# A change to a kernel

A Trainium2 kernel in raw Bass. Each change is traced through the code before it is run; then its result is given, and at the end why.

## The inputs

From the reference program:

~~~python
kernel_name = 'mk_gnn_resnorm_d4_gnn_r32_91e878'
~~~

The reference program's inputs, by name, type and shape:

~~~text
x: float32 [3125, 128]
src: int32 [53125]
dst: int32 [53125]
edge_attr_16: float32 [53125, 16]
edge_type_8: int32 [53125]
L0_gnn_node_proj_w: float32 [128, 128]
L0_gnn_node_proj_b: float32 [128]
L0_gnn_edge_W: float32 [2, 8, 128, 128]
L0_gnn_edge_b: float32 [2, 8, 128]
L0_gnn_gru_wih: float32 [2, 384, 128]
L0_gnn_gru_whh: float32 [2, 384, 128]
L0_gnn_gru_bih: float32 [2, 384]
L0_gnn_gru_bhh: float32 [2, 384]
L0_gnn_out_w: float32 [128, 128]
L0_gnn_out_b: float32 [128]
L1_gnn_W1: float32 [8, 128, 128]
L1_gnn_root1: float32 [128, 128]
L1_gnn_b1: float32 [128]
L1_gnn_W2: float32 [8, 128, 128]
L1_gnn_root2: float32 [128, 128]
L1_gnn_b2: float32 [128]
L1_gnn_W3: float32 [8, 128, 128]
L1_gnn_root3: float32 [128, 128]
L1_gnn_b3: float32 [128]
L1_gnn_res_w: float32 [128, 128]
L1_gnn_res_b: float32 [128]
L2_gnn_W: float32 [128, 128]
L2_gnn_b: float32 [128]
L3_gnn_W1: float32 [160, 128]
L3_gnn_b1: float32 [128]
L3_gnn_W2: float32 [128, 128]
L3_gnn_b2: float32 [128]
~~~

## The kernel

This version passes the check below. Parts that the changes do not touch are left out, as marked.

~~~python
from contextlib import ExitStack
import numpy as np
import concourse.bass as bass
from concourse import mybir
F32 = mybir.dt.float32
I32 = mybir.dt.int32
U8 = mybir.dt.uint8
ALU = mybir.AluOpType
ACT = mybir.ActivationFunctionType
AX = mybir.AxisListType
ds = bass.ds
P = 128
NODES = 3125
EDGES = 53125
NB = 26
NP = NB * P
TB = 25
NV = TB * P
BS = 126
NU = TB * BS
CB = 4
CH = CB * BS
NCH = -(-TB // CB)
SLOTS = 4
T = 8
A = 16
TC = T + A
G = 8
GE = G * P
NG = -(-EDGES // GE)
NT = NG * G
SUB = 4
PASSES = NG // SUB
AHEAD = 2
NONE = 8191
EPS = 1e-5
assert NG % SUB == 0 and NODES <= NU <= NV and NODES + P <= NP
SPAN = 512
# ... lines 39 to 44 stand in the diff
NW = -(-NODES // WD)
NWP = TB * (BS // WD)
HALF = NWP // 2
# ... lines 48 to 50 left out
RECORD_COLS = 4 * P + 4
FAR_CODE = 32767
RECS = NQ * P
RS, DS, SS, XS, NS = 8, 4, 4, 4, 3
GT = 5
# ... lines 56 to 64 left out
W_AT = {n: i * P for i, n in enumerate(W_NAMES)}
B_NAMES = (["proj"] + [f"{s}{l}_{g}" for l in range(2) for s in ("bih", "bhh") for g in "rzn"]
# ... lines 67 to 73 stand in the diff
    def did(self, ins):
        ins.then_inc(self.sem, 1)
        self.j += 1
    def settle(self):
        self.eng.wait_ge(self.sem, self.base + self.j)
    def do(self, ins):
        self.did(ins)
        self.settle()
    def enter(self, it, step):
        self.start, self.step, self.base, self.j = self.base + self.j, step, self.base + self.j + it * step, 0
    def leave(self, passes):
        assert self.j == self.step, self.j
        self.base, self.j = self.start + passes * self.step, 0
# ... lines 87 to 96 left out
def graph_kernel(nc, xT_d, dst_rows_d, dst_d, src_d, typ_d, mark_d, w_d, b_d, iota_d, out_d):
    with ExitStack() as ctx:
# ... lines 99 to 101 left out
        def q(name):
            if name not in sems:
                sems[name] = ctx.enter_context(nc.semaphore(name))
            return sems[name]
        def after(eng, name, run, count):
            eng.wait_ge(q(name), TOTALS[name] * (run - FIRST_RUN.get(name, 0)) + count)
# ... lines 108 to 110 left out
        def all_stored(eng, k):
            for b in range(TB - SLOTS, TB):
                stored(eng, k, b)
        def slot_wait(eng, name, slots, run, n, i, each=16):
# ... lines 115 to 119 left out
        x1_d = nc.dram_tensor("chunks", (RECS + 1, RECORD_COLS), F32).ap()
        srow_d = nc.dram_tensor("lanes_of_slots", (NTILE, P), U8).ap()
        lists_d = nc.dram_tensor("lists", (2, TB, NWP), F32).ap()
        inv_d = nc.dram_tensor("inverse_counts", (T, NU), F32).ap()
        inv_rows = inv_d.rearrange("t (n one) -> (t n) one", one=1)
        ps = ctx.enter_context(nc.psum_tensor("ps", [P, 8, 512], F32))
        w = sb("w", [P, len(W_NAMES) * P])
        bias = sb("bias", [P, len(B_NAMES)])
        iota = sb("iota", [P, 512])
# ... lines 129 to 131 left out
        acc = sb("acc", [P, NP])
        nodes = sb("nodes", [P, NP])
        tmp = sb("tmp", [P, 8, 512])
        src_lo = sb("src_lo", [P, NT])
        src_sb = sb("src_sb", [P, NT + G])
        stat = sb("stat", [P, 2, TB])
        flags = sb("flags", [P, 5])
        far_flag = sb("far_flag", [P, 1], I32)
        bad_f = sb("bad_f", [P, 1])
        bad_flag = sb("bad_flag", [P, 1], I32)
        bad_code = sb("bad_code", [P, 1])
# ... lines 143 to 145 left out
        deg = sb("deg", [P, 4, TB])
        dinv = sb("dinv", [P, TB])
# ... lines 148 to 154 stand in the diff
            valid = one("valid", [P, NT])
            payload = one("payload", [P, NT])
            base_f = one("base_f", [P, NG])
            base_i = one("base_i", [P, NG], I32)
            base_diag = one("base_diag", [NG, 2 * NG])
            first = one("first", [NG, 2])
# ... lines 161 to 167 stand in the diff
            sb1h = one("sb1h", [P, 2, TB * (G + 1)])
            sb_seen = one("sb_seen", [P, 2, TB * (G + 1)])
            sb_go = one("sb_go", [P, TB * (G + 1)])
            rank_prod = one("rank_prod", [P, TB * G])
            rank_f = one("rank_f", [P, 2, G])
            rank_i = one("rank_i", [P, 4, G], I32)
            slot_lane = one("slot_lane", [P, SUB, G])
            slot_col = one("slot_col", [P, SUB, G])
        with ExitStack() as slot_buffers:
# ... lines 177 to 183 left out
            deg_part = kept("deg_part", [P, NQ])
            with ExitStack() as layer_buffers:
# ... lines 186 to 190 left out
                xs = two("xs", [P, XS, RECORD_COLS])
# ... lines 192 to 195 left out
            with ExitStack() as gcn_buffers:
                def three(name, shape, dt=F32):
                    return gcn_buffers.enter_context(nc.sbuf_tensor(name, shape, dt))
                yrows = three("yrows", [P, TB, P])
                gmsg = three("gmsg", [P, MSLOTS, GT, P])
                ghot = three("ghot", [P, 3, GT, BS])
                gcn_lo = three("gcn_lo", [P, NTILE])
# ... lines 203 to 209 stand in the diff
                    return general_buffers.enter_context(nc.sbuf_tensor(name, shape, dt))
                gen_dst = four("gen_dst", [P, NT], I32)
# ... lines 212 to 224 left out
                gen_flat = four("gen_flat", [P, SLOTS * 1024])
        spaces = msg[:].rearrange("p s t d -> p (s t d)")
# ... lines 227 to 234 stand in the diff
        spare = agg_rows[:].rearrange("p a b -> p (a b)")
        dummy = rec[0:1, RS - 1, :]
        lst = dhot[:].rearrange("p a b -> p (a b)")
        pay_i, src1_i, code_i = [spare[:, i * 512:i * 512 + NTILE].bitcast(I32) for i in range(3)]
        none_f = spare[:, 3 * 512:3 * 512 + NTILE]
# ... lines 240 to 243 left out
        (cell_n, seen, before_w, chunk0, chunk1, cells, starts, origin, ends) = [
            lst[0:TB, i * 160:i * 160 + NWP] for i in range(9)]
        chunk0_i, chunk1_i, chunk0_s, chunk1_s = [lst[0:TB, i * 160:i * 160 + NWP].bitcast(I32) for i in range(9, 13)]
        col640, ends_max = lst[0:TB, 13 * 160:13 * 160 + 1], lst[0:TB, 13 * 160 + 1:13 * 160 + 2]
        def wt(name, n=1):
            return w[:, W_AT[name]:W_AT[name] + n * P]
# ... lines 250 to 261 left out
        def block_of(buf, b):
            return buf[:, b * BS:(b + 1) * BS]
        def in_chunk(buf, c, b):
            return buf[:, (b - c * CB) * BS:(b - c * CB + 1) * BS]
        def by_group(buf, cols):
            return buf.rearrange("p (k c) -> p k c", c=cols)
# ... lines 268 to 280 left out
        ROW_BANKS = {1: (3, 7), 2: (4, 5), 3: (3, 7), 4: (3, 7)}
# ... lines 282 to 287 stand in the diff
            tiles_at, turns_at = [[] for _ in range(NGG)], [[] for _ in range(NGG)]
# ... lines 289 to 297 left out
        def _(eng):
            eng.dma_start(bias[:], b_d).then_inc(q("loaded_x"), 16)
# ... lines 300 to 306 stand in the diff
            def table_stores(k, staged):
# ... lines 308 to 321 left out
            def layer(k):
                for i in range(NQ):
                    after(eng, "x1_evac", k, i + 1)
# ... lines 325 to 331 stand in the diff
                    if k >= 2 and i == 0:
# ... lines 333 to 338 left out
                    if k == 1 and i == 12 * QS:
                        eng.wait_ge(q("lists_stored"), 32)
                        eng.dma_start(pos_all, lists_d[0].partition_broadcast(P)).then_inc(q("lists_loaded"), 16)
# ... lines 342 to 348 stand in the diff
                        inv_load(gi)
# ... lines 350 to 361 left out
            table_stores(0, flat)
# ... lines 363 to 375 stand in the diff
            eng.wait_ge(q("lanes_stored"), 16)
            for s in range(NS - 1):
                lanes_load(1, s)
            for k in range(1, 5):
                if k == 2:
                    eng.wait_ge(q("inv_stored"), 16)
                layer(k)
            for c in range(NCH):
                n = len(blocks_of(c))
                eng.wait_ge(q("gcn_rows"), c + 1)
                eng.dma_start(gcn_table_d[c * CH:c * CH + width(c), :].rearrange("(b p) d -> p b d", p=BS),
                              yrows[0:BS, c * CB:c * CB + n, :]).then_inc(q("gcn_stored"), 16)
            for g in range(NG):
                if g >= SUB:
                    eng.wait_ge(q("attr_prod"), g - SUB + 1)
                eng.dma_start(amark[:, g % SUB, :], mark_d[:, g * G * TC:(g + 1) * G * TC])\
                   .then_inc(q(f"mark_loaded_{g % SUB}"), 16)
# ... lines 393 to 400 left out
        def _(eng):
# ... lines 402 to 429 left out
            eng.wait_ge(q("idx_staged"), NG + AHEAD)
            eng.wait_ge(q("far_known"), 1)
            with eng.If(eng.value_load(far_flag[0:1, 0:1], min_val=0, max_val=1) > 0):
                with eng.Fori(0, NG) as g:
                    eng.wait_ge(q("far_free"), g + 1)
                    eng.tensor_copy(idx_buf[:, 0, :], row_idx[:, ds(g * G, G)]).then_inc(q("far_idx"), 1)
# ... lines 436 to 440 left out
            for i in range(NQ):
                if i >= XS:
                    slot_wait(eng, "x1_stored", XS, 1, NQ, i - XS)
                eng.tensor_copy(xs[:, i % XS, 4 * P:RECORD_COLS], code[:, 4 * i:4 * i + 4]).then_inc(q("code_put"), 1)
            eng.wait_ge(q("dummy_stored"), 16)
            eng.wait_ge(q("idx_ready"), 2)
            for k in range(1, 5):
                for i in range(NQ - XS, NQ):
                    slot_wait(eng, "x1_stored", XS, k, NQ, i)
# ... lines 450 to 457 left out
            for g in range(NGG):
# ... lines 459 to 465 stand in the diff
        def _(eng):
            mm = eng.matmul
            def table(k, weight, source, c):
                for b in blocks_of(c):
                    p = b % 2
                    if b >= 2:
                        after(eng, "tab_act", k, b - 1)
                        after(eng, "tab_dve", k, b - 1)
                    mm(ps[0:BS, 2 * p, :], block_of(source, b), wt(weight, T)[:, 0:512], start=True, stop=True)
# ... lines 475 to 518 stand in the diff
                        with eng.Fori(0, TB) as b:
                            step = g * TB + b
                            eng.wait_ge(q("far_gathered"), (g + 1) * (16 * G))
                            eng.wait_ge(q("far_onehot"), step + 1)
# ... lines 523 to 529 stand in the diff
                with bad(eng):
# ... lines 531 to 554 left out
            def gru(l, c):
# ... lines 556 to 561 left out
                mm(bank(6, c), wt(f"wih{l}_n"), chunk(acc, c), start=True, stop=True).then_inc(q("gru_mm"), 1)
# ... lines 563 to 569 left out
            def turn_rows(k, c):
                if c >= 2:
                    after(eng, "rows_kept", k, c - 1)
                for b in blocks_of(c):
                    j = b - c * CB
                    last = mm(ps[0:BS, ROW_BANKS[k][c % 2], j * P:(j + 1) * P], block_of(feed(k), b), wt("ident"),
                              start=True, stop=True)
# ... lines 577 to 584 stand in the diff
                        mm(ps[0:TB, 6, 0:NWP], wb("before", TB, TB), cells, start=True, stop=True)\
                            .then_inc(q("starts_mm"), 1)
                    if k == 1 and i == 11 * QS:
                        eng.wait_ge(q("flags_known"), 1)
                        mm(ps[:, 6, 256:261], wt("ones"), flags[:], start=True, stop=True).then_inc(q("flags_mm"), 1)
# ... lines 590 to 656 left out
                    eng.sem_inc(q("summed"), SUB)
# ... lines 658 to 707 left out
            for c in range(NCH):
                if c >= 2:
                    eng.wait_ge(q("res_used"), c - 1)
                mm(bank(6 + c % 2, c), wt("res"), chunk(x, c), start=True, stop=True).then_inc(q("res_mm"), 1)
# ... lines 712 to 724 left out
            for i in range(NCH + 1):
                if i < NCH:
                    ln_spread(1, i, 6 + i % 2)
                if i >= 1:
# ... lines 729 to 732 left out
                    for b in blocks_of(c):
                        j = b - c * CB
# ... lines 735 to 741 stand in the diff
            for c in range(NCH):
# ... lines 743 to 759 left out
            for g in range(NGG):
# ... lines 761 to 770 stand in the diff
                    eng.wait_ge(q("attr_lane"), a + 1)
# ... lines 772 to 817 left out
        def _(eng):
            act = nc.scalar.activation
            st = Steps(eng, q("act_steps"))
            def table(k, c, staged):
                for b in blocks_of(c) if 0 <= c < NCH else ():
# ... lines 823 to 826 left out
                    act(staged[0:BS, s * 1024:s * 1024 + 512], ps[0:BS, 2 * (b % 2), :], ACT.Copy)\
                        .then_inc(q("tab_act"), 1)
            def stage(g, s):
# ... lines 830 to 855 stand in the diff
                act(hrow[0:BS, c * CB:c * CB + n, :].rearrange("p a b -> p (a b)"), ps[0:BS, ROW_BANKS[k][c % 2], 0:n * P],
                    ACT.Copy).then_inc(q("rows_kept"), 1)
            def layer(k):
                for i in range(NQ):
                    after(eng, "stage1_mm", k, i + 1)
                    if i >= XS:
                        slot_wait(eng, "x1_stored", XS, k, NQ, i - XS)
                    act(xs[:, i % XS, 0:4 * P], ps[:, STAGE1_BANKS[i % 3], :], ACT.Copy).then_inc(q("x1_evac"), 1)
                def keep_sums(gi):
# ... lines 865 to 869 left out
                    else:
                        act(out, got, ACT.Identity, bias=bs(f"b{k - 2}")).then_inc(q("acc_evac"), 1)
                if k == 1:
                    eng.wait_ge(q("inv_stored"), 16)
# ... lines 874 to 943 left out
            away = tmp[:, 2:6, :].rearrange("p a b -> p (a b)")
            for a in range(NG):
# ... lines 946 to 948 left out
                for t in range(G):
                    last = act(half[:, t * P:(t + 1) * P], iota[:, 0:P], ACT.Abs, scale=-1.0,
                               bias=src_lo[:, a * G + t:a * G + t + 1])
# ... lines 952 to 954 left out
                act(alane[:, a % 2, :, :].rearrange("p a b -> p (a b)"), half, ACT.Relu, scale=-1.0,
                    bias=wt("ones")[:, 0:1]).then_inc(q("attr_lane"), 1)
# ... lines 957 to 971 left out
        def _(eng):
            vec = nc.vector
            st = Steps(eng, q("dve_steps"))
            fst = Steps(eng, q("far_dve_steps"))
            gst = Steps(eng, q("general_dve_steps"))
            def over_tiles(buf, n):
                return buf.unsqueeze(2).to_broadcast([buf.shape[0], buf.shape[1], n])
            def over_lanes(row, n):
# ... lines 980 to 986 stand in the diff
                st.settle()
# ... lines 988 to 1013 left out
            def edge_data():
# ... lines 1015 to 1020 left out
                st.did(vec.memset(typ_f[:, NT:], 0.0))
# ... lines 1022 to 1035 stand in the diff
                st.did(vec.tensor_copy(base_i[:], ps[:, 7, 0:NG]))
                st.did(vec.tensor_copy(rank_prod[:, 0:NG], ps[:, 7, NG:2 * NG]))
                st.settle()
                st.do(vec.tensor_tensor(by_group(dst_lo[:, 0:NT], G), by_group(dst, G), over_tiles(base_f[:], G),
                                        ALU.subtract))
                vec.engine_nop().then_inc(q("rows_ready"), 1)
# ... lines 1042 to 1049 stand in the diff
                st.did(vec.tensor_reduce(flags[0:NG, 1:2], falls, AX.X, ALU.max))
                st.did(vec.tensor_reduce(flags[:, 2:3], rank_prod[:, 64:64 + NG - 1], AX.X, ALU.max))
# ... lines 1052 to 1054 left out
            def table(k, c, staged):
                for b in blocks_of(c) if 0 <= c < NCH else ():
# ... lines 1057 to 1060 left out
                    vec.tensor_copy(staged[0:BS, s * 1024 + 512:(s + 1) * 1024], ps[0:BS, 2 * (b % 2) + 1, :])\
                       .then_inc(q("tab_dve"), 1)
            def first_loop():
                def spread(g, s):
# ... lines 1065 to 1067 left out
                    last.then_inc(q("onehot"), 1)
                eng.sem_inc(q("added"), 1)
                eng.sem_inc(q("counted"), 1)
# ... lines 1071 to 1077 stand in the diff
                        base = eng.value_load(base_i[0:1, ds(g, 1)], min_val=0, max_val=NP - P)
                        own = sb1h[:, s % 2, :].rearrange("p (b t) -> p b t", t=G + 1)
                        seen_before = sb_seen[:, (s + 1) % 2, :].rearrange("p (b t) -> p b t", t=G + 1)
                        eng.wait_ge(q("count_mm"), g + (SUB - 1))
# ... lines 1082 to 1084 left out
                        st.settle()
                        vec.tensor_tensor_scan(sb_seen[:, s % 2, :], sb_go[:], sb1h[:, s % 2, :], 0.0, ALU.mult, ALU.add)\
# ... lines 1087 to 1093 stand in the diff
                        prod = rank_prod[:].rearrange("p (b t) -> p b t", t=G)
                        st.do(vec.tensor_tensor(prod, own[:, :, 1:G + 1],
# ... lines 1096 to 1100 left out
                        st.did(vec.tensor_scalar(rank_i[:, 2, :], rank_i[:, 0, :], 9, None, ALU.arith_shift_right))
# ... lines 1102 to 1110 stand in the diff
                        for t in range(G):
                            last = vec.tensor_scalar(lane1h[:, s % 2, t, :], iota[:, 0:P], slot_lane[:, s, t:t + 1],
                                                     payload[:, ds(g * G + t, 1)], ALU.is_equal, ALU.mult)
                        last.then_inc(q("lane_ready"), 1)
                        eng.wait_ge(q("summed"), g + (1 + SUB))
                        eng.wait_ge(q("added"), g + 1)
                        vec.tensor_tensor(acc[:, ds(base, P)], acc[:, ds(base, P)], ps[:, s % 2, 0:P], ALU.add)\
# ... lines 1118 to 1127 stand in the diff
            def far():
                eng.wait_ge(q("far_known"), 1)
                with eng.If(eng.value_load(far_flag[0:1, 0:1], min_val=0, max_val=1) > 0):
                    eng.sem_inc(q("far_free"), 1)
                    with eng.Fori(0, NG) as g:
                        tiles = ds(g * G, G)
                        with eng.Fori(0, TB) as b:
# ... lines 1135 to 1141 stand in the diff
                            fst.settle()
                            fst.do(vec.scalar_tensor_tensor(out=far_lo[:], in0=iota[:, ds(b, 1)].to_broadcast([P, G]),
# ... lines 1144 to 1155 left out
            def general(k):
                weighted = 2 <= k < GCN
                with bad(eng):
# ... lines 1159 to 1180 left out
                    with eng.Fori(0, NG) as g:
                        tiles = ds(g * G, G)
# ... lines 1183 to 1219 left out
            def slots():
                eng.wait_ge(q("placed"), NG + 2)
                st.do(vec.tensor_copy(pay_i, ps[:, 7, 0:NTILE]))
# ... lines 1223 to 1232 stand in the diff
                st.settle()
                st.did(vec.tensor_scalar(gcn_idx[:], gcn_idx[:], float(NU - 1), None, ALU.min))
                vec.tensor_tensor(code[:], code[:], none_f, ALU.add).then_inc(q("code_ready"), 1)
# ... lines 1236 to 1254 left out
            def place_cells():
# ... lines 1256 to 1259 left out
                st.did(vec.tensor_tensor(origin, chunk0, starts, ALU.subtract))
# ... lines 1261 to 1273 stand in the diff
                vec.tensor_copy(bad_flag[:], bad_f[:]).then_inc(q("bad_known"), 1)
                st.settle()
            def list_half(i):
                cols = slice(i * HALF, (i + 1) * HALF)
# ... lines 1278 to 1283 left out
                st.do(vec.tensor_reduce(idx_f, org_all[:, :, cols].rearrange("p s v -> p v s"), AX.X, ALU.add))
# ... lines 1285 to 1292 stand in the diff
                              21: invert_counts}}.get(k, {})
                for i in range(NQ):
# ... lines 1295 to 1301 left out
                    vec.tensor_scalar(shot[0:BS, i % SS, :], srow[0:BS, s_ % NS, (i % QS) * SPAN:(i % QS + 1) * SPAN],
                                      lane_no1[0:BS], None, ALU.is_equal).then_inc(q("shot"), 1)
# ... lines 1304 to 1326 left out
            def scale_sums(k, i):
# ... lines 1328 to 1332 left out
                after(eng, "win_mm", k, tri_of(i)[-1] + 1)
# ... lines 1334 to 1340 stand in the diff
                vec.tensor_scalar(deg[0:BS, 0, :], deg[0:BS, 0, :], 1.0, None, ALU.max).then_inc(q("degree"), 1)
# ... lines 1342 to 1366 left out
            def ln_keep(r, c, bank_no):
                after(eng, "ln_sq", r, c + 1)
                vec.tensor_copy(chunk(acc, c), bank(bank_no, c)).then_inc(q("ln_kept"), 1)
# ... lines 1370 to 1413 left out
            for i in range(NCH + 1):
                if i < NCH:
                    st.do(vec.scalar_tensor_tensor(out=chunk(h, i), in0=chunk(acc, i), scalar=0.0, in1=chunk(res, i),
                                                   op0=ALU.max, op1=ALU.add))
                    vec.tensor_tensor(chunk(acc, i), chunk(h, i), chunk(x, i), ALU.add).then_inc(q("ln_in"), 1)
# ... lines 1419 to 1421 left out
            for i in range(NCH + 1):
                if i < NCH:
                    ln_apply(1, i, 6 + i % 2)
                if i >= 1:
# ... lines 1426 to 1428 left out
                    vec.tensor_tensor(yrows[0:BS, c * CB:c * CB + n, :], by_group(ps[0:BS, 4 + c % 2, 0:n * P], P),
                                      over_tiles(dinv[0:BS, c * CB:c * CB + n], P), ALU.mult).then_inc(q("gcn_rows"), 1)
# ... lines 1431 to 1441 left out
            attr_at, turn_at = attr_plan()
# ... lines 1443 to 1449 stand in the diff
                attrs = by_group(amark[:, a % SUB, :], TC)[:, :, T:TC]
# ... lines 1451 to 1456 left out
                last.then_inc(q("attr_prod"), 1)
            def attr_sums():
                eng.wait_ge(q("attr_mm"), NG)
                vec.tensor_tensor(by_group(by_src[0:BS, :], A), by_group(ps[0:BS, 7, 0:TB * A], A),
                                  over_tiles(deg[0:BS, 3, :], A), ALU.mult).then_inc(q("by_src_ready"), 1)
            def keep_turned(c):
                eng.wait_ge(q("turn_mm"), c + 1)
                vec.tensor_copy(chunk(nodes, c)[SRC_ROWS], ps[SRC_ROWS, 7, 0:width(c)]).then_inc(q("turn_used"), 1)
            turned = 0
            for g in range(NGG):
# ... lines 1467 to 1473 stand in the diff
                    attr(a)
# ... lines 1475 to 1513 left out
def _layout(v):
    f32 = np.float32
    def tiles(a, fill):
# ... lines 1517 to 1523 left out
    cols = {"proj": v["L0_gnn_node_proj_b"], "out": v["L0_gnn_out_b"], "res": v["L1_gnn_res_b"],
# ... lines 1525 to 1572 left out
~~~

## The check

Each version is built for the chip and then run in the instruction-level simulator with its race detector on. The run must end, and the outputs must be finite and agree with the reference within bounds. A version can fail by a data race, a semaphore race, a deadlock, NaN or inf, wrong values, a read of memory that it has not written, or a refusal by the build. The simulator fills memory that was never written with NaN and refuses most reads of bytes that still belong to an earlier tile. The race detector takes semaphore waits and drains, with what follows from them, as order. Queue order serves between TensorE's matmuls and transposes, except in the row-tile case below; on another engine it does not order a compute instruction's write after an earlier compute instruction's read, whatever the distance. It also counts as data races, when nothing orders them, two engines on one PSUM bank and 32-partition quadrant, reads included; two matmuls from different row tiles of one tiling mode into one bank and quadrant; and two Pool instructions in which different Q7 cores both read or both write the same 16 partitions, the cores being counted from each operand's start partition. A wait on an engine's compute instruction covers its earlier compute instructions. Most reads of SBUF or PSUM bytes last written under another tensor's name are refused, padding included.

## Change 1, to the kernel above

~~~diff
--- before.py
+++ after.py
@@ -39,6 +39,9 @@
 QS = 5
 NQ = TB * QS
 NTILE = NQ * 4
+QCOLS = 4 * TB
+NEAR = 3 * QCOLS
+SEGMENTS = ((0, 5), (5, 8), (8, PASSES))
 CAP = QS * SPAN
 WD = 21
 WT = WD * T
@@ -67,7 +70,9 @@
            + [f"both{l}_{g}" for l in range(2) for g in "rz"]
            + ["out", "res", "b0", "b1", "b2", "gcn", "mlp1", "mlp2", "eps"])
 B_AT = {n: i for i, n in enumerate(B_NAMES)}
-DST_ROWS, SRC_ROWS, SB_ROWS = slice(32, 32 + TC), slice(64, 64 + A), slice(64, 64 + TB)
+DST_ROWS, SRC_ROWS, SB_ROWS = slice(96, 96 + TC), slice(32, 32 + A), slice(64, 64 + TB)
+TYPE_ROWS, COUNT_ROWS = slice(96, 96 + T), slice(64, 96 + TC)
+MC, MT = 32 + TC, 32
 class Steps:
     def __init__(self, eng, sem):
         self.eng, self.sem, self.base, self.j = eng, sem, 0, 0
@@ -148,7 +153,7 @@
         with ExitStack() as loop_buffers:
             def one(name, shape, dt=F32):
                 return loop_buffers.enter_context(nc.sbuf_tensor(name, shape, dt))
-            big = one("big", [P, 2, 4096])
+            big = one("big", [P, 2, G * NEAR])
             row_idx = one("row_idx", [P, NT + AHEAD * G], I32)
             dst_lo = one("dst_lo", [P, NT + G])
             typ_f = one("typ_f", [P, NT + G])
@@ -161,7 +166,7 @@
             far_lo = one("far_lo", [P, G])
             far_w = one("far_w", [P, G])
             msg = one("msg", [P, SUB, G, P])
-            mark = one("mark", [P, SUB, G * TC])
+            mark = one("mark", [P, SUB, G, MC])
             idx_buf = one("idx_buf", [P, SUB, G], I32)
             onehot = one("onehot", [P, 2, G, P])
             lane1h = one("lane1h", [P, 2, G, P])
@@ -203,7 +208,6 @@
                 amark = three("amark", [P, SUB, G * TC])
                 alane = three("alane", [P, 2, G, P])
                 aprod = three("aprod", [P, 2, G, TB * A])
-                ahi = three("ahi", [P, 2, G * TB])
                 by_src = three("by_src", [P, TB * A])
             with ExitStack() as general_buffers:
                 def four(name, shape, dt=F32):
@@ -227,8 +231,8 @@
         dst, src, typ = [spaces[:, i * NT:(i + 1) * NT].bitcast(I32) for i in range(3)]
         scratch = spaces[:, 3 * NT:4 * NT]
         flat = big[:].rearrange("p a b -> p (a b)")
-        ROWS = 6144
-        ZERO = 4096
+        lanes_flat = lane1h[:].rearrange("p a b c -> p (a b c)")
+        rows_i, falls = lanes_flat[0:NG, 0:GE].bitcast(I32), lanes_flat[0:NG, GE:2 * GE - 1]
         tmp_flat = tmp[:].rearrange("p a b -> p (a b)")
         agg = [agg_rows[:, i, :].rearrange("p (t n) -> p t n", t=T) for i in range(2)]
         inv = [tmp_flat[:, i * T * GW * WD:(i + 1) * T * GW * WD].rearrange("p (t n) -> p t n", t=T) for i in range(2)]
@@ -282,6 +286,15 @@
         REL = {1: "edge1_0", 2: "rel0_0", 3: "rel1_0", 4: "rel2_0"}
         FAR_STEPS = NG * TB
         GCN = 5
+        def near_passes():
+            for at, (p0, p1) in enumerate(SEGMENTS):
+                ends_here = at < len(SEGMENTS) - 1
+                yield p0, p1 - ends_here, [at] * SUB
+                if ends_here:
+                    yield p1 - 1, p1, [at] * (SUB - 1) + [at + 1]
+        def gcn_tile(n):
+            r = n % (4 * QS)
+            return r // 4 * QCOLS + n // (4 * QS) * 4 + r % 4
         def feed(k):
             return x if k == 2 else h
         def attr_plan():
@@ -300,7 +313,7 @@
             eng.dma_start(w[:, 0:P], w_d[:, 0:P]).then_inc(q("loaded_x"), 16)
             eng.dma_start(x[:], xT_d).then_inc(q("loaded_x"), 16)
             eng.dma_start(w[:, P:W_FIRST * P], w_d[:, P:W_FIRST * P]).then_inc(q("loaded_w"), 16)
-            eng.dma_start(flat[0:NG, ROWS:ROWS + GE].bitcast(I32), dst_rows_d).then_inc(q("loaded"), 16)
+            eng.dma_start(rows_i, dst_rows_d).then_inc(q("loaded"), 16)
             for buf, d in ((dst, dst_d), (src, src_d), (typ, typ_d), (iota[:], iota_d)):
                 eng.dma_start(buf, d).then_inc(q("loaded"), 16)
             eng.dma_start(w[:, W_FIRST * P:], w_d[:, W_FIRST * P:]).then_inc(q("loaded_rest"), 16)
@@ -325,7 +338,8 @@
                     if k == 1:
                         eng.wait_ge(q("code_put"), i + 1)
                     cols = RECORD_COLS if k == 1 else 4 * P
-                    eng.dma_start(x1_d[i * P:(i + 1) * P, 0:cols], xs[:, i % XS, 0:cols])\
+                    at = (i % TB * QS + i // TB) * P
+                    eng.dma_start(x1_d[at:at + P, 0:cols], xs[:, i % XS, 0:cols])\
                        .then_inc(q(f"x1_stored_{i % XS}"), 16)
                     if i % QS == 0 and i // QS + NS - 1 < TB:
                         lanes_load(k, i // QS + NS - 1)
@@ -342,7 +356,7 @@
                         eng.dma_start(org_all, lists_d[1].partition_broadcast(P)).then_inc(q("lists_loaded"), 16)
                 if k == 1:
                     eng.wait_ge(q("inv_ready"), 1)
-                    eng.dma_start(inv_d, acc[32:32 + T, 0:NU]).then_inc(q("inv_stored"), 16)
+                    eng.dma_start(inv_d, acc[TYPE_ROWS, 0:NU]).then_inc(q("inv_stored"), 16)
                 else:
                     for gi in range(2, NGRP):
                         after(eng, "agg_evac", k, 4 * (gi - 1))
@@ -363,13 +377,15 @@
             with eng.Fori(0, PASSES) as it:
                 for s in range(SUB):
                     eng.wait_ge(q("count_mm"), it * SUB + s + 1)
-                    eng.dma_start(mark[:, s, :], mark_d[:, ds((it * SUB + s) * (G * TC), G * TC)])\
+                    eng.dma_start(mark[:, s, :, MT:], mark_d[:, ds((it * SUB + s) * (G * TC), G * TC)]
+                                  .rearrange("p (t c) -> p t c", c=TC))\
                        .then_inc(q(f"mark_loaded_{s}"), 16)
             eng.wait_ge(q("far_known"), 1)
             with eng.If(eng.value_load(far_flag[0:1, 0:1], min_val=0, max_val=1) > 0):
                 with eng.Fori(0, NG) as g:
                     eng.wait_ge(q("far_free"), g + 1)
-                    eng.dma_start(mark[:, 0, :], mark_d[:, ds(g * (G * TC), G * TC)]).then_inc(q("far_marks"), 16)
+                    eng.dma_start(mark[:, 0, :, MT:], mark_d[:, ds(g * (G * TC), G * TC)]
+                                  .rearrange("p (t c) -> p t c", c=TC)).then_inc(q("far_marks"), 16)
             eng.wait_ge(q("lanes_ready"), 1)
             eng.dma_start(srow_d.rearrange("(i c) p -> c i p", c=NQ), srow_u8[0:NQ]).then_inc(q("lanes_stored"), 16)
             eng.dma_start(x1_d[RECS:RECS + 1, :], dummy).then_inc(q("dummy_stored"), 16)
@@ -459,7 +475,7 @@
                 if g >= MSLOTS:
                     eng.wait_ge(q("gcn_sum"), g - MSLOTS + 1)
                 for t in range(GT):
-                    c = g * GT + t
+                    c = gcn_tile(g * GT + t)
                     rows_of(gmsg[:, g % MSLOTS, t, :], gcn_table_d, gcn_idx[:, c:c + 1], q(f"gathered_{g % MSLOTS}"))
             general(GCN)
         @block.tensor
@@ -475,44 +491,43 @@
                     mm(ps[0:BS, 2 * p + 1, :], block_of(source, b), wt(weight, T)[:, 512:1024], start=True, stop=True)\
                         .then_inc(q("tab_mm"), 1)
             def first_loop():
-                def place(slot):
+                def place(slot, at):
                     for t in range(G):
-                        last = mm(ps[:, 7, 0:NTILE], lane1h[:, slot, t, :], big[:, slot, t * NTILE:(t + 1) * NTILE],
+                        last = mm(ps[:, 7, at * QCOLS:at * QCOLS + NEAR], lane1h[:, slot, t, :],
+                                  big[:, slot, t * NEAR:(t + 1) * NEAR],
                                   start=False, stop=False, skip_group_check=True)
                     last.then_inc(q("placed"), 1)
+                eng.wait_ge(q("zeros"), 1)
                 eng.sem_inc(q("count_mm"), SUB)
                 eng.sem_inc(q("placed"), 1)
-                eng.wait_ge(q("zeros"), 1)
-                mm(ps[:, 7, 0:NTILE], wt("ones"), flat[:, ZERO:ZERO + NTILE], start=True, stop=False, skip_group_check=True)
-                with eng.Fori(0, PASSES) as it:
-                    for s in range(SUB):
-                        g = it * SUB + s
-                        own = sb1h[:, s % 2, :].rearrange("p (b t) -> p b t", t=G + 1)
-                        ahead = sb_seen[:, s % 2, :].rearrange("p (b t) -> p b t", t=G + 1)
-                        eng.wait_ge(q("sb_known"), g + 1)
-                        mm(ps[:, 4 + s % 2, 0:TB * G], wt("before"), own[:, :, 1:G + 1], start=True, stop=False)
-                        mm(ps[:, 4 + s % 2, 0:TB * G], wt("ones"), ahead[:, :, 0:G], start=False, stop=True)\
-                            .then_inc(q("rank_mm"), 1)
-                        eng.wait_ge(q("onehot"), g + 1)
-                        eng.wait_ge(q(f"gathered_{s}"), (it + 1) * (16 * G))
-                        for t in range(G):
-                            last = mm(ps[:, s % 2, 0:P], msg[:, s, t, :], onehot[:, s % 2, t, :], start=t == 0,
-                                      stop=t == G - 1)
-                        last.then_inc(q("summed"), 1)
-                        eng.wait_ge(q("marked"), g + 1)
-                        for t in range(G):
-                            mm(ps[DST_ROWS, 2 + s % 2, 0:P], mark[:, s, t * TC:(t + 1) * TC], onehot[:, s % 2, t, :],
-                               start=t == 0, stop=t == G - 1)
-                        for t in range(G):
-                            last = mm(ps[SB_ROWS, 2 + s % 2, 0:P], own[:, :, t + 1], onehot[:, s % 2, t, :],
-                                      start=t == 0, stop=t == G - 1)
-                        last.then_inc(q("count_mm"), 1)
-                        eng.wait_ge(q("tile_ready"), g + 1)
-                        eng.wait_ge(q("lane_ready"), g + 1)
-                        place((s + 1) % 2)
+                mm(ps[:, 7, 0:NTILE], wt("ones"), lanes_flat[:, GE:GE + NTILE], start=True, stop=False, skip_group_check=True)
+                for at, (p0, p1) in enumerate(SEGMENTS):
+                    with eng.Fori(p0, p1) as it:
+                        for s in range(SUB):
+                            g = it * SUB + s
+                            own = sb1h[:, s % 2, :].rearrange("p (b t) -> p b t", t=G + 1)
+                            ahead = sb_seen[:, s % 2, :].rearrange("p (b t) -> p b t", t=G + 1)
+                            eng.wait_ge(q("sb_known"), g + 1)
+                            mm(ps[:, 4 + s % 2, 0:TB * G], wt("before"), own[:, :, 1:G + 1], start=True, stop=False)
+                            mm(ps[:, 4 + s % 2, 0:TB * G], wt("ones"), ahead[:, :, 0:G], start=False, stop=True)\
+                                .then_inc(q("rank_mm"), 1)
+                            eng.wait_ge(q("onehot"), g + 1)
+                            eng.wait_ge(q(f"gathered_{s}"), (it + 1) * (16 * G))
+                            for t in range(G):
+                                last = mm(ps[:, s % 2, 0:P], msg[:, s, t, :], onehot[:, s % 2, t, :], start=t == 0,
+                                          stop=t == G - 1)
+                            last.then_inc(q("summed"), 1)
+                            eng.wait_ge(q("marked"), g + 1)
+                            for t in range(G):
+                                last = mm(ps[COUNT_ROWS, 2 + s % 2, 0:P], mark[:, s, t, :], onehot[:, s % 2, t, :],
+                                          start=t == 0, stop=t == G - 1)
+                            last.then_inc(q("count_mm"), 1)
+                            eng.wait_ge(q("tile_ready"), g + 1)
+                            eng.wait_ge(q("lane_ready"), g + 1)
+                            place((s + 1) % 2, at)
                 eng.wait_ge(q("tile_ready"), NG + 1)
                 eng.wait_ge(q("lane_ready"), NG + 1)
-                place((NG - 1) % 2)
+                place((NG - 1) % 2, len(SEGMENTS) - 1)
             def far():
                 with eng.If(eng.value_load(far_flag[0:1, 0:1], min_val=0, max_val=1) > 0):
                     with eng.Fori(0, NG) as g:
@@ -523,7 +538,7 @@
                             for t in range(G):
                                 mm(ps[:, 0, 0:P], msg[:, 0, t, :], onehot[:, 0, t, :], start=t == 0, stop=t == G - 1)
                             for t in range(G):
-                                last = mm(ps[DST_ROWS, 2, 0:P], mark[:, 0, t * TC:(t + 1) * TC], onehot[:, 0, t, :],
+                                last = mm(ps[DST_ROWS, 2, 0:P], mark[:, 0, t, MT:], onehot[:, 0, t, :],
                                           start=t == 0, stop=t == G - 1)
                             last.then_inc(q("far_mm"), 1)
             def general(k):
@@ -577,8 +592,8 @@
                 last.then_inc(q("rows_mm"), 1)
             def spread_slots(k):
                 for i in range(NQ):
-                    sb_ = i // QS
-                    if i % QS == 0 and sb_ % CB == 0:
+                    sb_ = i % TB
+                    if i < TB and sb_ % CB == 0:
                         after(eng, "rows_kept", k, sb_ // CB + 1)
                     if k == 1 and i == 6 * QS:
                         eng.wait_ge(q("cells_known"), 1)
@@ -735,7 +750,7 @@
                         last = mm(ps[0:BS, 4 + c % 2, j * P:(j + 1) * P], block_of(x, b), wt("gcn"), start=True, stop=True)
                     last.then_inc(q("gcn_mm"), 1)
             for b in range(TB):
-                last = mm(ps[0:BS, 3, b:b + 1], block_of(nodes, b)[32:32 + T], wt("ones")[32:32 + T, 0:1], start=True,
+                last = mm(ps[0:BS, 3, b:b + 1], block_of(nodes, b)[TYPE_ROWS], wt("ones")[TYPE_ROWS, 0:1], start=True,
                           stop=True)
             last.then_inc(q("dst_degree_mm"), 1)
             eng.wait_ge(q("gcn_rows"), NCH)
@@ -761,10 +776,9 @@
                 eng.wait_ge(q("ghot"), g + 1)
                 eng.wait_ge(q(f"gathered_{g % MSLOTS}"), 16 * G * PASSES + 16 * GT * (g // MSLOTS + 1))
                 for t in range(GT):
-                    c = g * GT + t
-                    b = c // (4 * QS)
+                    b = (g * GT + t) // (4 * QS)
                     last = mm(in_chunk(ps[:, b // CB, :], b // CB, b), gmsg[:, g % MSLOTS, t, :], ghot[:, g % 3, t, :],
-                              start=c % (4 * QS) == 0, stop=c % (4 * QS) == 4 * QS - 1)
+                              start=(g * GT + t) % (4 * QS) == 0, stop=(g * GT + t) % (4 * QS) == 4 * QS - 1)
                 last.then_inc(q("gcn_sum"), 1)
                 for a in attr_at[g]:
                     eng.wait_ge(q("attr_prod"), a + 1)
@@ -830,26 +844,27 @@
                 eng.wait_ge(q("summed"), g + 1)
                 act(idx_buf[:, s % SUB, :], row_idx[:, ds(g * G, G)], ACT.Copy).then_inc(q("idx_staged"), 1)
             def first_loop():
-                away = tmp[:].rearrange("p a b -> p (a b)")[:, 0:G * NTILE]
+                away = tmp_flat[:, 0:G * NEAR]
                 for s in range(AHEAD):
                     stage(s, s)
                 all_stored(eng, 0)
                 eng.sem_inc(q("tile_ready"), 1)
-                with eng.Fori(0, PASSES) as it:
-                    st.enter(it, SUB)
-                    for s in range(SUB):
-                        g = it * SUB + s
-                        stage(g + AHEAD, s + AHEAD)
-                        eng.wait_ge(q("slot_known"), g + 1)
-                        eng.wait_ge(q("tile_ready"), g + 1)
-                        for t in range(G):
-                            last = act(away[:, t * NTILE:(t + 1) * NTILE], iota[:, 0:NTILE], ACT.Abs, scale=-1.0,
-                                       bias=slot_col[:, s, t:t + 1])
-                        st.do(last)
-                        eng.wait_ge(q("placed"), g + 1)
-                        act(big[:, s % 2, 0:G * NTILE], away, ACT.Relu, scale=-1.0, bias=wt("ones")[:, 0:1])\
-                            .then_inc(q("tile_ready"), 1)
-                    st.leave(PASSES)
+                for p0, p1, ats in near_passes():
+                    with eng.Fori(p0, p1) as it:
+                        st.enter(it - p0, SUB)
+                        for s in range(SUB):
+                            g = it * SUB + s
+                            stage(g + AHEAD, s + AHEAD)
+                            eng.wait_ge(q("slot_known"), g + 1)
+                            eng.wait_ge(q("tile_ready"), g + 1)
+                            for t in range(G):
+                                last = act(away[:, t * NEAR:(t + 1) * NEAR], iota[:, ats[s] * QCOLS:ats[s] * QCOLS + NEAR], ACT.Abs, scale=-1.0,
+                                           bias=slot_col[:, s, t:t + 1])
+                            st.do(last)
+                            eng.wait_ge(q("placed"), g + 1)
+                            act(big[:, s % 2, :], away, ACT.Relu, scale=-1.0, bias=wt("ones")[:, 0:1])\
+                                .then_inc(q("tile_ready"), 1)
+                        st.leave(p1 - p0)
             def keep_rows(k, c):
                 after(eng, "rows_mm", k, c + 1)
                 n = len(blocks_of(c))
@@ -980,7 +995,6 @@
                 return row.unsqueeze(1).to_broadcast([row.shape[0], n, row.shape[1]])
             def window_starts():
                 eng.wait_ge(q("loaded"), 5 * 16)
-                rows_i = flat[0:NG, ROWS:ROWS + GE].bitcast(I32)
                 st.did(vec.memset(flags[:], 0.0))
                 st.did(vec.tensor_reduce(first[:, 0:1], rows_i, AX.X, ALU.min))
                 st.did(vec.tensor_reduce(first[:, 1:2], rows_i, AX.X, ALU.max))
@@ -1022,14 +1036,16 @@
                 st.did(vec.memset(src_sb[:, NT:], 0.0))
                 st.did(vec.memset(sb_seen[:], 0.0))
                 st.did(vec.memset(sb_go[:], 1.0))
-                st.did(vec.memset(lane1h[:, 1, :, :], 0.0))
+                st.did(vec.memset(lanes_flat[:, GE:], 0.0))
                 st.settle()
                 st.did(vec.memset(sb_go[:].rearrange("p (b t) -> p b t", t=G + 1)[:, :, 0:1], 0.0))
                 st.did(vec.tensor_tensor(rank_prod[:, 0:P], wt("ident"), iota[:, 0:P], ALU.mult))
-                vec.memset(flat[:, ZERO:ZERO + 4096], 0.0).then_inc(q("zeros"), 1)
+                st.did(vec.memset(mark[:], 0.0))
                 st.settle()
                 st.do(vec.tensor_reduce(lane_no[:], rank_prod[:, 0:P], AX.X, ALU.add))
                 st.do(vec.tensor_scalar(lane_no1[:], lane_no[:], 1.0, None, ALU.add))
+                all_stored(eng, 0)
+                vec.memset(big[:, 1, :], 0.0).then_inc(q("zeros"), 1)
             def windows():
                 eng.wait_ge(q("base_mm"), 1)
                 st.did(vec.tensor_copy(base_f[:], ps[:, 7, 0:NG]))
@@ -1042,8 +1058,6 @@
                 st.do(vec.scalar_tensor_tensor(out=valid[:], in0=dst_lo[:, 0:NT], scalar=float(P), in1=valid[:],
                                                op0=ALU.is_ge, op1=ALU.mult))
                 vec.tensor_reduce(flags[:, 0:1], valid[:], AX.X, ALU.max).then_inc(q("far_lanes"), 1)
-                rows_i = flat[0:NG, ROWS:ROWS + GE].bitcast(I32)
-                falls = flat[0:NG, ROWS + GE:ROWS + 2 * GE - 1]
                 st.did(vec.tensor_tensor(falls, rows_i[:, 0:GE - 1], rows_i[:, 1:GE], ALU.is_gt))
                 st.did(vec.tensor_tensor(rank_prod[:, 64:64 + NG - 1], rank_prod[:, 0:NG - 1], base_f[:, 1:NG], ALU.is_gt))
                 st.settle()
@@ -1071,7 +1085,7 @@
                 eng.sem_inc(q("lane_ready"), 1)
                 spread(0, 0)
                 with eng.Fori(0, PASSES) as it:
-                    st.enter(it, 11 * SUB)
+                    st.enter(it, 10 * SUB)
                     for s in range(SUB):
                         g = it * SUB + s
                         tiles = ds(g * G, G)
@@ -1087,7 +1101,9 @@
                            .then_inc(q("sb_known"), 1)
                         spread(g + 1, s + 1)
                         eng.wait_ge(q(f"mark_loaded_{s}"), (it + 1) * 16)
-                        vec.tensor_tensor(by_group(mark[:, s, :], TC)[:, :, 0:T],
+                        vec.tensor_tensor(mark[:, s, :, 0:TB], over_lanes(iota[:, 0:TB], G), over_tiles(src_sb[:, tiles], TB),
+                                          ALU.is_equal)
+                        vec.tensor_tensor(mark[:, s, :, MT:MT + T],
                                           over_tiles(typ_f[:, tiles], T), over_lanes(iota[:, 0:T], G),
                                           ALU.is_equal).then_inc(q("marked"), 1)
                         eng.wait_ge(q("rank_mm"), g + 1)
@@ -1102,9 +1118,9 @@
                         st.did(vec.tensor_scalar(rank_i[:, 3, :], rank_i[:, 0, :], 3, None, ALU.bitwise_and))
                         st.settle()
                         st.did(vec.tensor_copy(slot_lane[:, s, :], rank_i[:, 1, :]))
-                        st.do(vec.scalar_tensor_tensor(out=rank_f[:, 1, :], in0=rank_i[:, 2, :], scalar=4.0,
+                        st.do(vec.scalar_tensor_tensor(out=rank_f[:, 1, :], in0=rank_i[:, 2, :], scalar=float(QCOLS),
                                                        in1=rank_i[:, 3, :], op0=ALU.mult, op1=ALU.add))
-                        vec.scalar_tensor_tensor(out=slot_col[:, s, :], in0=src_sb[:, tiles], scalar=4.0 * QS,
+                        vec.scalar_tensor_tensor(out=slot_col[:, s, :], in0=src_sb[:, tiles], scalar=4.0,
                                                  in1=rank_f[:, 1, :], op0=ALU.mult, op1=ALU.add)\
                            .then_inc(q("slot_known"), 1)
                         eng.wait_ge(q("placed"), g + 1)
@@ -1118,10 +1134,8 @@
                            .then_inc(q("added"), 1)
                         eng.wait_ge(q("count_mm"), g + (1 + SUB))
                         eng.wait_ge(q("counted"), g + 1)
-                        st.did(vec.tensor_tensor(nodes[DST_ROWS, ds(base, P)], nodes[DST_ROWS, ds(base, P)],
-                                                 ps[DST_ROWS, 2 + s % 2, 0:P], ALU.add))
-                        vec.tensor_tensor(nodes[SB_ROWS, ds(base, P)], nodes[SB_ROWS, ds(base, P)],
-                                          ps[SB_ROWS, 2 + s % 2, 0:P], ALU.add).then_inc(q("counted"), 1)
+                        vec.tensor_tensor(nodes[COUNT_ROWS, ds(base, P)], nodes[COUNT_ROWS, ds(base, P)],
+                                          ps[COUNT_ROWS, 2 + s % 2, 0:P], ALU.add).then_inc(q("counted"), 1)
                     st.leave(PASSES)
                 eng.wait_ge(q("added"), 1 + NG)
                 eng.wait_ge(q("counted"), 1 + NG)
@@ -1135,7 +1149,7 @@
                             step, block_b = g * TB + b, ds(b * P, P)
                             eng.wait_ge(q("far_marks"), (g + 1) * 16)
                             fst.enter(step, 6)
-                            fst.did(vec.tensor_tensor(by_group(mark[:, 0, :], TC)[:, :, 0:T], over_tiles(typ_f[:, tiles], T),
+                            fst.did(vec.tensor_tensor(mark[:, 0, :, MT:MT + T], over_tiles(typ_f[:, tiles], T),
                                                       over_lanes(iota[:, 0:T], G), ALU.is_equal))
                             fst.did(vec.tensor_scalar(far_lo[:], dst_lo[:, tiles], base_f[:, ds(g, 1)], None, ALU.add))
                             fst.did(vec.tensor_scalar(far_w[:], dst_lo[:, tiles], float(P), None, ALU.is_ge))
@@ -1223,10 +1237,12 @@
                 st.did(vec.tensor_scalar(src1_i, pay_i, 15, None, ALU.arith_shift_right))
                 st.did(vec.tensor_scalar(code_i, pay_i, 32767, None, ALU.bitwise_and))
                 st.settle()
+                st.did(vec.tensor_scalar(none_f, src1_i, 0.0, None, ALU.is_gt))
                 vec.tensor_copy(src1[:], src1_i).then_inc(q("src1_ready"), 1)
                 st.did(vec.memset(dummy[:, 0:4 * P], 0.0))
                 st.did(vec.memset(dummy[:, 4 * P:], float(FAR_CODE)))
                 eng.wait_ge(q("src1_ready"), 1)
+                st.do(vec.tensor_reduce(flags[:, 4:5], none_f, AX.X, ALU.add))
                 st.did(vec.tensor_copy(code[:], code_i))
                 st.did(vec.tensor_scalar(none_f, src1[:], 0.0, float(FAR_CODE), ALU.is_equal, ALU.mult))
                 st.did(vec.tensor_scalar(gcn_idx[:], code_i, 3, None, ALU.arith_shift_right))
@@ -1261,13 +1277,15 @@
                 st.did(vec.tensor_tensor(ends, starts, cells, ALU.add))
                 st.settle()
                 st.did(vec.tensor_reduce(ends_max, ends, AX.X, ALU.max))
-                st.did(vec.tensor_scalar(flags[0:TB, 4:5], seen[:, NWP - 1:NWP], float(CAP), None, ALU.is_gt))
                 vec.tensor_scalar(origin, origin, col640, None, ALU.add).then_inc(q("lists_ready"), 1)
                 st.settle()
                 vec.tensor_scalar(flags[0:TB, 3:4], ends_max, float(P), None, ALU.is_gt).then_inc(q("flags_known"), 1)
             def judge():
                 eng.wait_ge(q("flags_mm"), 1)
-                st.do(vec.tensor_reduce(bad_f[:], ps[:, 6, 256:261], AX.X, ALU.max))
+                st.did(vec.tensor_reduce(bad_f[:], ps[:, 6, 256:260], AX.X, ALU.max))
+                st.did(vec.tensor_scalar(bad_code[:], ps[:, 6, 260:261], float(EDGES), None, ALU.is_lt))
+                st.settle()
+                st.do(vec.tensor_tensor(bad_f[:], bad_f[:], bad_code[:], ALU.max))
                 st.do(vec.tensor_scalar(bad_f[:], bad_f[:], 1.0, None, ALU.min))
                 st.did(vec.tensor_scalar(bad_code[:], bad_f[:], 100000.0, None, ALU.mult))
                 st.did(vec.tensor_scalar(ok_f[:], bad_f[:], -1.0, 1.0, ALU.mult, ALU.add))
@@ -1285,8 +1303,8 @@
                 st.do(vec.tensor_scalar(idx_f, idx_f, lane_no[:], float(RECS), ALU.add, ALU.min))
                 vec.tensor_scalar(idx[:, cols], idx_f, 0.0, None, ALU.max).then_inc(q("idx_ready"), 1)
             def invert_counts():
-                rows_ = acc[32:32 + T, 0:NU]
-                st.do(vec.tensor_scalar(rows_, nodes[32:32 + T, 0:NU], 1.0, None, ALU.max))
+                rows_ = acc[TYPE_ROWS, 0:NU]
+                st.do(vec.tensor_scalar(rows_, nodes[TYPE_ROWS, 0:NU], 1.0, None, ALU.max))
                 vec.reciprocal(rows_, rows_).then_inc(q("inv_ready"), 1)
             def layer(k):
                 beside = {1: {1: count_cells, 8: place_cells, 13: judge, 16: lambda: list_half(0), 18: lambda: list_half(1),
@@ -1334,7 +1352,7 @@
                 vec.tensor_tensor(agg_part(agg, i), tri_view(i), agg_part(inv, i), ALU.mult).then_inc(q("agg_evac"), 1)
             def degrees():
                 with eng.If(eng.value_load(bad_flag[0:1, 0:1], min_val=0, max_val=1) < 1):
-                    vec.tensor_reduce(deg[0:BS, 0, :], by_group(deg_part[0:BS, :], QS), AX.X, ALU.add)\
+                    vec.tensor_reduce(deg[0:BS, 0, :], deg_part[0:BS, :].rearrange("p (q s) -> p s q", s=TB), AX.X, ALU.add)\
                        .then_inc(q("deg_summed"), 1)
                     eng.wait_ge(q("deg_summed"), 1)
                 st.did(vec.tensor_scalar(deg[0:BS, 2, :], deg[0:BS, 0, :], 0.0, None, ALU.is_gt))
@@ -1443,7 +1461,9 @@
             def attr(a):
                 if a >= 2:
                     eng.wait_ge(q("attr_mm"), a - 1)
-                hi = by_group(ahi[:, a % 2, :], TB)
+                if a >= 1:
+                    eng.wait_ge(q("attr_prod"), a)
+                hi = by_group(ps[:, 6, P:P + G * TB], TB)
                 st.do(vec.tensor_tensor(hi, over_lanes(iota[:, 0:TB], G), over_tiles(src_sb[:, a * G:(a + 1) * G], TB),
                                         ALU.is_equal))
                 slot_wait(eng, "mark_loaded", SUB, 2, NG, a)
@@ -1467,7 +1487,7 @@
                 if g >= 3:
                     eng.wait_ge(q("gcn_sum"), g - 2)
                 for t in range(GT):
-                    c = g * GT + t
+                    c = gcn_tile(g * GT + t)
                     last = vec.tensor_scalar(ghot[:, g % 3, t, :], iota[:, 0:BS], gcn_lo[:, c:c + 1], None, ALU.is_equal)
                 last.then_inc(q("ghot"), 1)
                 for a in attr_at[g]:
~~~

### Trace

1. Hunks in order.
- Constants: `QCOLS` = 100, `NEAR` = 300, `SEGMENTS` = (0,5), (5,8), (8,13); NG = 52, PASSES = 13, NTILE = 500.
- Rows: `DST_ROWS` 96:120, `SRC_ROWS` 32:48, `TYPE_ROWS` 96:104, `COUNT_ROWS` 64:120, MC = 56, MT = 32.
- `big` shrinks to [P, 2, 2400]; `mark` becomes [P, 4, 8, 56]; `ahi` goes.
- `rows_i` and `falls` move from `flat` into `lane1h`.
- New `near_passes`, `gcn_tile`.
- Sync: `x1_d` rows permuted, `inv_d` stored from `TYPE_ROWS`, marks loaded into columns 32:56.
- Pool and VectorE GCN tiles go through `gcn_tile`.
- TensorE: `place` writes a 300-column window of bank 7; zero operand from `lanes_flat`; one count matmul group; `sb_ = i % TB`; degree matmul on partitions 96:104.
- ScalarE loop split by `near_passes`.
- VectorE: memsets changed, `zeros` moves behind `all_stored(eng, 0)`; new unsignalled write of `mark[..., 0:TB]`; steps 11 to 10; slot columns; new flag 4 and `judge`; `degrees` regrouped; `hi` moves to `ps[:, 6, P:P + G * TB]`.

2. Does the staging of table 0 still fit `big`? `table_stores(0, flat)` passes `flat`, and `table` writes `staged[0:BS, s * 1024:(s + 1) * 1024]`. With SLOTS = 4 that is columns 0:4096 of 4800. `big[:, 1, :]` is columns 2400:4800 and overlaps slots 2 and 3. `all_stored(eng, 0)` stands before `vec.memset(big[:, 1, :], 0.0)`, so the stores have read them. Whether VectorE's own `table(0, ...)` copies come before `edge_data` is decided in lines left out.

3. `lane1h` as scratch: [P, 2, 8, 128] gives 2048 columns. `rows_i` is 0:1024 (slot 0), `falls` is 1024:2047 (slot 1) on partitions 0:52. `windows` writes 0/1 values into `falls` and reads them in the reduce to `flags[0:NG, 1:2]`; `edge_data` zeroes `lanes_flat[:, GE:]`. If `windows` ran after `edge_data`, `falls` would overlay the zeros read by the bank 7 opening matmul and by `place(1, 0)` at g = 0. `windows` reads `valid`, `dst`; the call order is left out. For a sorted `dst`, `falls` holds zeros either way. The printed lines leave this open.

4. Windows of `place`. At step g TensorE runs `place((s + 1) % 2, at)` for group g − 1, with `at` of g's segment. ScalarE's passes: (0,4,[0,0,0,0]), (4,5,[0,0,0,1]), (5,7,[1,1,1,1]), (7,8,[1,1,1,2]), (8,13,[2,2,2,2]). Group 18 is built with at 0 and placed at g = 19 with at 0. Group 19 is built with at 1 and placed at g = 20 with at 1. Group 31 is built with 2, placed at g = 32 with 2. Group 51 is placed by the final call with at 2: columns 200:500 of bank 7 and of `iota`. The two sides agree on every group.

5. Do the ranks stay inside the windows? The column is `4 * src_sb + 100 * (rank >> 9) + (rank & 3)`. A block expects 1024 × 126 / 3125 = 41.3 edges per group. Window 0 needs rank < 1536 up to group 18 (about 785). Window 1 needs 512 ≤ rank < 2048 for groups 19 to 30 (785 to 1280). Window 2 needs rank ≥ 1024 from group 31: about 1280 with deviation near 35. Block 24 holds 101 nodes: 33.1 × 31 = 1026 at group 31, right at the edge. Some of its edges may have rank below 1024 and be dropped. Flag 4 counts placed slots, and `judge` sets `bad_f` when the sum is below EDGES, which sends work to the `general` path. A drop changes the route; it does not by itself give wrong values.

6. Flag 4 ordering: `none_f` is written before the `src1_ready` instruction, whose wait covers it; `st.do` settles the reduce before `none_f` is rewritten. `judge` reads `ps[:, 6, 256:261]` after `flags_mm`, and settles before combining. Both accesses are VectorE's.

7. Step counts. ScalarE: one `st.do` per s, `enter(it - p0, SUB)`, `leave(p1 - p0)`; bases run 16, 20, 28, 32, 52. VectorE lost one `st.did` per s, so 10 × SUB matches. `away` takes 2400 of 4096 columns.

8. The new write `mark[:, s, :, 0:TB]`. Its earlier reader is the count matmul of group g − 4, which brings `count_mm` to 4 + (g − 4) + 1 = g + 1. VectorE has waited `count_mm` ≥ g + 3 at the top of step g, which covers it. TensorE reads after `marked` ≥ g + 1, and that increment sits on the next VectorE instruction, covering the earlier one. The DMA fills columns 32:56, disjoint from 0:25. Columns 25:32 are written by `vec.memset(mark[:], 0.0)`.

9. Is that memset ordered against the first mark DMAs? Sync waits `count_mm` ≥ 1..4, met by `eng.sem_inc(q("count_mm"), SUB)`, now placed after `eng.wait_ge(q("zeros"), 1)`. `zeros` fires on a VectorE instruction later than the memset. The sequencer increment follows the wait in TensorE's stream, so the chain holds.

10. Count matmul: 56 output columns from partition 64, rows 64:89 blocks, 89:96 zeros, 96:104 types, 104:120 attributes. The VectorE add has one SBUF tensor start, 64, and one PSUM input. The degree matmul has both operands at partition 96; the Trainium skill, "TensorE: Matmul & The Clock Gate", lists 96 among the tile positions. It formerly used row tile 32; all 25 matmuls share one row tile as before. `invert_counts` keeps input and output at 96.

11. Stage 1 order: chunk i is now fifth i // 25 of block i % 25; `code[:, 4 * i:4 * i + 4]` is column 100q + 4b, matching. It is stored at record `(b * QS + q) * P`. `srow_d.rearrange("(i c) p -> c i p", c=NQ)` and `srow[..., s_ % NS, (i % QS) * SPAN:...]` stay; both follow the column order, five chunks per load. `rows_kept` waits at i = 0, 4, …, 24 for 1 … 7. `gcn_tile(0)` = 0, (4) = 100, (20) = 4, (499) = 400 + 96 + 3 = 499, a permutation. `deg_part` as `(q s)` matches.

12. `hi` in PSUM bank 6, columns 128:328. The Trainium skill, "PSUM — Partial Sum Buffer", states that two engines on one bank and quadrant collide even on disjoint columns. The fp32 write and single PSUM input are legal. The wait `attr_prod` ≥ a orders the rewrite after the product's read. In the GCN loop TensorE writes `ps[:, b // CB, :]` for b = 0 … 24; b = 24 gives bank 6, columns 0:126, all partitions, for tiles 480 … 499, groups g = 96 … 99. Those matmuls wait on `ghot` ≥ g + 1, which covers every `attr(a)` issued at groups up to 95. VectorE writes bank 6 after them only if `attr_at[96..99]` is non-empty. All 52 `attr` calls must precede `attr_sums` and seven turns, which `attr_plan` places in the same loop, so the calls plausibly end earlier; the plan's body is left out. The other side: `attr(0)` against earlier TensorE and VectorE use of bank 6 (`ln_spread`, `ln_apply`). VectorE itself applied those chunks and produced `gcn_rows` before the loop; lines 743 to 759 are left out. Columns 128 onward avoid the 126 accumulating columns.

13. Weighing. No fault is certain on the printed lines. Open points rank: a bank 6 conflict from `hi`, the `falls` overlay, a refusal at partition 96, a fall to the `general` path. The riskiest new access is the VectorE write of `hi` in bank 6, closed against the last block's matmuls by `eng.wait_ge(q("ghot"), g + 1)` and against itself by `eng.wait_ge(q("attr_prod"), a)`. The forecast is a pass.

Verdict before the run: it passes the check (chance of passing: 60 in 100).

### Result

The version passed the check. It also gave the right result on a Trainium2 chip.

## Why change 1 passed

A near version read memory that it had not written, or went out of bounds:

~~~text
RuntimeError: Attempt to read data for sbuf tensor big (id: 28) accessed memory that's partially uninitialized
~~~

From that version to this one:

~~~diff
--- before.py
+++ after.py
@@ -501,6 +501,4 @@
                 eng.sem_inc(q("count_mm"), SUB)
                 eng.sem_inc(q("placed"), 1)
-                after(eng, "tab_act", 0, TB)
-                after(eng, "tab_dve", 0, TB)
                 mm(ps[:, 7, 0:NTILE], wt("ones"), lanes_flat[:, GE:GE + NTILE], start=True, stop=False, skip_group_check=True)
                 for at, (p0, p1) in enumerate(SEGMENTS):
@@ -1044,8 +1042,9 @@
                 st.did(vec.tensor_tensor(rank_prod[:, 0:P], wt("ident"), iota[:, 0:P], ALU.mult))
                 st.did(vec.memset(mark[:], 0.0))
-                vec.memset(flat[:, SLOTS * 1024:], 0.0).then_inc(q("zeros"), 1)
                 st.settle()
                 st.do(vec.tensor_reduce(lane_no[:], rank_prod[:, 0:P], AX.X, ALU.add))
                 st.do(vec.tensor_scalar(lane_no1[:], lane_no[:], 1.0, None, ALU.add))
+                all_stored(eng, 0)
+                vec.memset(big[:, 1, :], 0.0).then_inc(q("zeros"), 1)
             def windows():
                 eng.wait_ge(q("base_mm"), 1)
~~~

The weakest place is the first trip of the first loop. At g = 0 TensorE runs `place((s + 1) % 2, at)` with slot 1, before ScalarE has written any tile there. It reads `big[:, 1, t * NEAR:(t + 1) * NEAR]` on all 128 partitions, which is `flat` columns 2400:4800, since `G * NEAR` = 2400. Those bytes must be written, and finite, even though they multiply a zeroed `lane1h` slot.

The table staging covers columns 0:4096 but only partitions `0:BS`, that is 0:126. The near version zeroed only `flat[:, SLOTS * 1024:]`, columns 4096:4800. Partitions 126 and 127 of columns 2400:4096 were therefore never written. The message names `big` as partially uninitialized; it does not name the reader, which is likely that first `place`.

This version runs `vec.memset(big[:, 1, :], 0.0).then_inc(q("zeros"), 1)`, which covers the whole slot on every partition. `all_stored(eng, 0)` stands before it, because slot 1 overlaps staging slots 2 and 3, which the table stores read. TensorE's `eng.wait_ge(q("zeros"), 1)` puts the first `place` after the memset. The kernel before the change was protected by `vec.memset(flat[:, ZERO:ZERO + 4096], 0.0)`, its whole slot 1.

The rule comes from the check and the message (unwritten memory may as a rule not be read); the coverage comes from the code.

The trace in hindsight. The forecast was right. Step 2 came closest to the deciding lines: it found the overlap of `big[:, 1, :]` with staging slots 2 and 3 and the guard `all_stored(eng, 0)`. It did not state that the first `place` reads slot 1 on 128 partitions while staging writes 126, and step 13 named `hi` in bank 6 as the riskiest access instead. Steps 2, 3, 11 and 12 rested on left-out lines; step 5 rested on estimated ranks. The result settles, for these inputs, the bank 6 conflict, the `falls` overlay and operands at partition 96. It does not show whether the `general` path ran.

To carry over. When a buffer is resized and a pipelined loop reads a slot before its first producer has run, check that the priming memset covers that whole slot on every partition read, since earlier users may have written fewer partitions. Check also that the memset waits for the earlier readers of the bytes it now overlaps.
